# A change to a kernel

A Trainium2 kernel in raw Bass. Each change is traced through the code before it is run; then its result is given, and at the end why.

## The inputs

The reference program's inputs, by name, type and shape:

~~~text
x: float32 [64, 64, 256]
cond_256: float32 [64, 64]
L0_cond_norm_w: float32 [256, 64]
L0_cond_up_w: float32 [2048, 256]
L0_cond_down_w: float32 [256, 1024]
L1_cond_attn_gamma_w: float32 [256, 64]
L1_cond_attn_beta_w: float32 [256, 64]
L1_cond_W_q: float32 [256, 256]
L1_cond_W_k: float32 [256, 256]
L1_cond_W_v: float32 [256, 256]
L1_cond_W_o: float32 [256, 256]
L1_cond_attn_alpha_w: float32 [256, 64]
L1_cond_ffn_gamma_w: float32 [256, 64]
L1_cond_ffn_beta_w: float32 [256, 64]
L1_cond_gate_w: float32 [1024, 256]
L1_cond_hidden_w: float32 [1024, 256]
L1_cond_out_w: float32 [256, 1024]
L1_cond_out_b: float32 [256]
L1_cond_ffn_alpha_w: float32 [256, 64]
L2_cond_Wd: float32 [128, 256]
L2_cond_bd: float32 [128]
L2_cond_Wu: float32 [256, 128]
L2_cond_bu: float32 [256]
L2_cond_Wdd: float32 [32768, 64]
L2_cond_bdd: float32 [32768]
L2_cond_Wdu: float32 [32768, 64]
L2_cond_bdu: float32 [32768]
L3_cond_weight: float32 [256]
L3_cond_bias: float32 [256]
L3_cond_lin_w: float32 [256, 64]
L3_cond_lin_b: float32 [256]
~~~

## The kernel

This version passes the check below. Parts that the changes do not touch are left out, as marked.

~~~python
from contextlib import ExitStack
import concourse.bass as bass
from concourse import mybir
FP32 = mybir.dt.float32
FP32R = mybir.dt.float32r
BF16 = mybir.dt.bfloat16
ALU = mybir.AluOpType
ACT = mybir.ActivationFunctionType
AX = mybir.AxisListType
P = 128
B, L, D, C = 64, 64, 256, 64
T = B * L
DH = D // P
FF = 1024
FC = FF // P
HEADS, HD = 16, 16
BN = 128
# ... lines 18 to 28 left out
GT3, GB3 = 512, 512 // L
GEN_N = 2 * DH * BN
GEN_CALLS = P // 4
SLOT = GB3 * GEN_N
SPLITS = ((0, 0), (0, 1), (1, 0))
class Step:
    def __init__(self, t, k, n, turns=0):
        self.t, self.k, self.n, self.turns = t, k, n, turns
    def live(self, lag):
        return not isinstance(self.t, int) or 0 <= self.t - lag < self.n
    def first(self):
        return isinstance(self.t, int) and self.t == 0
    def last(self, lag):
        return isinstance(self.t, int) and self.t - lag == self.n - 1
    def first_tile(self, lag):
        return isinstance(self.t, int) and self.t == lag
    def at(self, lag):
        return self.t - lag if lag else self.t
    def turn(self, lag, ring):
        return (self.t - lag - self.slot(lag, ring)) // ring + 1
    def slot(self, lag, ring):
        return (self.k - lag) % ring
def pipeline(eng, n, lags, unroll, body, start=0, stop=None):
    first = max(unroll, lags + 1)
    turns = (n - first) // unroll
    for t in range(start, first):
        body(Step(t, t % unroll, n))
    if turns > 0:
        with eng.Fori(0, turns) as i:
            for k in range(first, first + unroll):
                body(Step(i * unroll + k, k % unroll, n, i))
    for t in range(first + max(turns, 0) * unroll, n + lags if stop is None else stop):
        body(Step(t, t % unroll, n))
def wait(eng, sem, count):
    if not isinstance(count, int) or count > 0:
        eng.wait_ge(sem, count)
def hold(eng, passed):
    eng.sem_inc(passed, 1)
def program(nc, io, out):
    with ExitStack() as ctx:
        def sb(name, shape, dt=FP32, c=ctx):
            return c.enter_context(nc.sbuf_tensor(name, shape, dt))
        bank = [ctx.enter_context(nc.psum_tensor(f"bank{i}", [P, 512], FP32)) for i in range(8)]
        core = dict(
# ... lines 73 to 75 left out
            ones=sb("ones", [P, P]),
            ident=sb("ident", [P, P]),
            ident_bf=sb("ident_bf", [P, P], BF16),
            vecs=sb("vecs", [P, 16]),
            rstd0=sb("rstd0", [P, T // P]),
            wscale=sb("wscale", [P, 4]),
# ... lines 82 to 85 left out
        core["mlp_sems"] = {n: ctx.enter_context(nc.semaphore("m_" + n)) for n in "xn_done h_done h_hi_done h_ready".split()}
# ... lines 87 to 95 left out
        adapter_w = nc.dram_tensor("adapter_w", [B, P * GEN_N], FP32, kind="Internal").ap()
        base_w = nc.dram_tensor("base_w", [2, P // 2 * GEN_N], FP32, kind="Internal").ap()
        slot_loaded = [ctx.enter_context(nc.semaphore(f"slot_loaded{i}")) for i in range(T // GT3)]
# ... lines 99 to 108 left out
V_OUTB, V_BD, V_BU, V_LNW, V_LNB, V_LINB, V_EVEN, V_ODD = 0, 2, 3, 5, 7, 9, 11, 12
def prologue(nc, io, core, bank, up, downq):
    NCH = 8
    CH = T // NCH
    UP = 2 * FF // 4
    x, cond, vecs, wscale = core["x"], core["cond"], core["vecs"], core["wscale"]
    with ExitStack() as c:
        def sb(name, shape, dt=FP32):
            return c.enter_context(nc.sbuf_tensor(name, shape, dt))
        def sem(name):
            return c.enter_context(nc.semaphore(name))
# ... lines 120 to 123 left out
        sq = core["stat"][:, 0:2 * DH * CH].rearrange("p (i h t) -> p i h t", i=2, h=DH)
        sq_sum = core["stat"][:, 2 * DH * CH:2 * (DH + 1) * CH].rearrange("p (i t) -> p i t", i=2)
# ... lines 126 to 135 left out
        def _(sp):
            sp.dma_start(cond_t[:], io["cond_t"]).then_inc(loaded_small, 16)
            sp.dma_start(cond_w[:], io["cond_w"]).then_inc(loaded_small, 16)
            sp.dma_start(vecs[:, 0:13], io["vecs"]).then_inc(loaded_small, 16)
# ... lines 140 to 147 left out
        def _(pool):
            nc.gpsimd.memset(core["ones"][:], 1.0).then_inc(pool_done, 1)
            for i in range(NCH):
# ... lines 151 to 153 left out
                nc.gpsimd.tensor_tensor(sq_sum[:, i % 2, :], sq[:, i % 2, 0, :], sq[:, i % 2, 1, :], ALU.add).then_inc(squares_summed, 1)
        @block.tensor
        def _(pe):
# ... lines 157 to 164 left out
            for i in range(NCH):
# ... lines 166 to 171 left out
                if i == 4:
                    pe.wait_ge(down_sum, 1)
                    nc.tensor.matmul(bank[3][:, 0:1], core["ones"][:], wscale[:, 0:1], start=True, stop=True).then_inc(down_total, 1)
        @block.scalar
        def _(act):
            for i in range(NCH):
# ... lines 178 to 180 left out
                nc.scalar.activation(sq[:, i % 2, :, :], x[:, :, i * CH:(i + 1) * CH], ACT.Square).then_inc(squares, 1)
# ... lines 182 to 184 left out
                if i == 3:
                    act.wait_ge(loaded_small, 64)
                    act.wait_ge(cond_ready, 1)
                    for h in range(DH):
                        nc.scalar.activation(cond[:, TAR, h, :], bank[1][:, (3 * DH + h) * B:(3 * DH + h + 1) * B], ACT.Tanh,
                                             bias=vecs[:, V_LINB + h:V_LINB + h + 1]).then_inc(act_step, 1)
# ... lines 191 to 193 left out
            nc.scalar.activation(core["rstd0"][:], bank[2][:, 0:T // P], ACT.Ln, scale=1.0 / D,
                                 bias=wscale[:, 3:4]).then_inc(act_step, 1)
            act.wait_ge(act_step, 3)
            nc.scalar.activation(core["rstd0"][:], core["rstd0"][:], ACT.Exp, scale=-0.5).then_inc(act_step, 1)
        @block.vector
        def _(ve):
# ... lines 200 to 221 left out
            nc.vector.tensor_reduce(wscale[:, 0:1], down_f[:], AX.X, ALU.add, apply_absolute_value=True).then_inc(down_sum, 1)
# ... lines 223 to 229 left out
def attention_rstd(nc, act, core, t):
    S = core["att_sems"]
    st = core["stat"][:, bass.ds(t * GT1, GT1)]
    nc.scalar.activation(st, st, ACT.Ln, scale=1.0 / D, bias=core["wscale"][:, 3:4]).then_inc(S["ln_done"], 1)
    act.wait_ge(S["ln_done"], t + 1)
    hold(act, S["passed"])
    nc.scalar.activation(st, st, ACT.Exp, scale=-0.5).then_inc(S["rstd_done"], 1)
def attention_input(nc, pool, core, t, k, part):
    x, cond, stat, h, S = core["x"], core["cond"], core["stat"], core["att_in"], core["att_sems"]
# ... lines 239 to 242 left out
    if part == 0:
        pool.wait_ge(S["rstd_done"], t + 1)
        wait(pool, S["h_ready"], t)
        nc.gpsimd.tensor_tensor(h[:], x[:, :, bass.ds(t * GT1, GT1)], stat[:, bass.ds(t * GT1, GT1)].unsqueeze(1).to_broadcast([P, DH, GT1]),
                                ALU.mult).then_inc(S["xn_done"], 1)
    elif part == 1:
        pool.wait_ge(S["xn_done"], 2 * t + 1)
        nc.gpsimd.tensor_tensor(hb, hb, of_batches(GAMMA1), ALU.mult).then_inc(S["xn_done"], 1)
        pool.wait_ge(S["xn_done"], 2 * t + 2)
        nc.gpsimd.tensor_tensor(hb, hb, of_batches(BETA1), ALU.add).then_inc(S["h_done"], 1)
    else:
        pool.wait_ge(S["h_hi_done"], t + 1)
        nc.gpsimd.tensor_tensor(lo, h[:], hi.bitcast(FP32), ALU.subtract).then_inc(S["h_ready"], 1)
def attention_input_high(nc, act, core, t, k):
    S = core["att_sems"]
    act.wait_ge(S["h_done"], t + 1)
    nc.scalar.activation(core["att_parts"][0][k], core["att_in"][:], ACT.Copy).then_inc(S["h_hi_done"], 1)
def layer0(nc, io, core, bank, up, downq):
    N = T // P
    BT = P // L
    x, cond, stat, wscale = core["x"], core["cond"], core["stat"], core["wscale"]
    WCH = W1 // N
    with ExitStack() as c:
        def sb(name, shape, dt=FP32):
            return c.enter_context(nc.sbuf_tensor(name, shape, dt))
        def sem(name):
            return c.enter_context(nc.semaphore(name))
# ... lines 270 to 277 left out
        sq, sq_sum = sb("sq0", [P, 2, DH, P]), sb("sq0_sum", [P, 2, P])
# ... lines 279 to 286 left out
        yt_ready, x_done, sq_done, ss_ready, ss_done = (sem("yt_ready"), sem("x_done"), sem("sq_done"),
# ... lines 288 to 290 left out
        passed, sq_sum_done = sem("passed"), sem("sq_sum_done")
        block = c.enter_context(nc.Block())
        @block.sync
        def _(sp):
            def body(s):
                wait(sp, w1_lo_done, s.at(3))
                sp.dma_start(stage[:, s.slot(0, 4), :], io["w1_t"][:, bass.ds(s.at(0) * WCH, WCH)]).then_inc(
# ... lines 298 to 300 left out
        def _(pool):
            def split_tile(s):
# ... lines 303 to 305 left out
                nc.gpsimd.tensor_tensor(xs[:, k].rearrange("p h (b l) -> p h b l", b=BT),
                                        x[:, :, bass.ds(t * P, P)].rearrange("p h (b l) -> p h b l", b=BT),
                                        cond[:, NORM, :, bass.ds(t * BT, BT)].unsqueeze(3).to_broadcast([P, DH, BT, L]),
                                        ALU.mult).then_inc(xs_done, 1)
# ... lines 310 to 314 left out
            def body(s):
# ... lines 316 to 322 left out
                if s.live(3):
                    k = s.slot(3, 2)
                    pool.wait_ge(sq_done, s.at(3) + 1)
                    wait(pool, ss_ready, s.at(4))
                    nc.gpsimd.tensor_tensor(sq_sum[:, k], sq[:, k, 0], sq[:, k, 1], ALU.add).then_inc(sq_sum_done, 1)
# ... lines 328 to 334 left out
        def _(pe):
# ... lines 336 to 348 left out
            def body(s):
# ... lines 350 to 360 left out
                if s.live(4):
                    pe.wait_ge(sq_sum_done, s.at(4) + 1)
                    wait(pe, ss_done, s.at(4))
                    nc.tensor.matmul(ss_ps, core["ones"][:], sq_sum[:, s.slot(4, 2), :], start=True, stop=True).then_inc(ss_ready, 1)
                if s.live(2):
                    pe.wait_ge(y_done, s.at(2) + 1)
                    wait(pe, x_done, s.at(2))
# ... lines 368 to 378 left out
        def _(act):
            nc.scalar.preload_act_table_set("gelu_and_others")
            def body(s):
# ... lines 382 to 385 left out
                if s.live(1):
                    act.wait_ge(small_step, 4 * s.at(1) + 4)
                    wait(act, q_done, s.at(2))
                    nc.scalar.activation(rounded[:, s.slot(1, 2)], h[:, s.slot(1, 2)], ACT.Copy, bias=ROUND,
                                         scale=small[:, s.slot(1, 4), 2:3]).then_inc(round_done, 1)
                if s.live(3):
                    act.wait_ge(x_done, s.at(3) + 1)
                    wait(act, sq_sum_done, s.at(4))
                    hold(act, passed)
                    nc.scalar.activation(sq[:, s.slot(3, 2)], x[:, :, bass.ds(s.at(3) * P, P)], ACT.Square).then_inc(sq_done, 1)
                for j in range(2):
                    if s.live(0):
# ... lines 398 to 400 left out
                        nc.scalar.activation(gelu[:, j, :], bank[2 * j + 1][:, :], ACT.Gelu,
                                             scale=core["rstd0"][:, bass.ds(s.at(0), 1)]).then_inc(gelu_done, 1)
                    if j == 0 and s.live(2):
                        act.wait_ge(y_ready, s.at(2) + 1)
                        wait(act, yt_ready, s.at(2))
                        nc.scalar.activation(y[:], y_ps, ACT.Copy,
                                             scale=small[:, s.slot(2, 4), 3:4]).then_inc(y_done, 1)
# ... lines 408 to 420 left out
        def _(ve):
            def body(s):
                if s.live(3):
                    t = s.at(3)
                    ve.wait_ge(yt_ready, t + 1)
                    xt = x[:, :, bass.ds(t * P, P)]
                    nc.vector.tensor_tensor(xt, xt, yt_ps, ALU.add).then_inc(x_done, 1)
# ... lines 428 to 431 left out
                if s.live(0):
                    t, k = s.at(0), s.slot(0, 2)
                    wait(ve, round_done, s.at(1))
                    for j in range(2):
                        ve.wait_ge(gelu_done, 2 * t + j + 1)
                        nc.vector.scalar_tensor_tensor(out=h[:, k, j * 512:(j + 1) * 512], in0=bank[2 * j][:, :],
                                                       scalar=core["rstd0"][:, bass.ds(t, 1)], in1=gelu[:, j, :],
                                                       op0=ALU.mult, op1=ALU.mult).then_inc(h_done, 1)
# ... lines 440 to 444 left out
                    nc.vector.tensor_scalar(m[:, 1:2], m[:, 0:1], 1e-5, 1.0 / 127.0, ALU.max, ALU.mult).then_inc(small_step, 1)
                    ve.wait_ge(small_step, 4 * t + 2)
                    nc.vector.reciprocal(m[:, 2:3], m[:, 1:2]).then_inc(small_step, 1)
                    nc.vector.tensor_scalar(m[:, 3:4], m[:, 0:1], 1e-5, wscale[:, 0:1], ALU.max, ALU.mult).then_inc(small_step, 1)
                if s.live(4):
                    ve.wait_ge(ss_ready, s.at(4) + 1)
                    nc.vector.tensor_copy(stat[:, bass.ds(s.at(4) * P, P)], ss_ps).then_inc(ss_done, 1)
            pipeline(ve, N, 4, 4, body)
def mlp_input(nc, pool, core, t, k, parts):
    x, cond, stat, h, S = core["x"], core["cond"], core["stat"], core["mlp_in"], core["mlp_sems"]
# ... lines 455 to 458 left out
    if 0 in parts:
        wait(pool, S["h_ready"], t)
        nc.gpsimd.tensor_tensor(h[:], x[:, :, bass.ds(t * GT3, GT3)], stat[:, bass.ds(t * GT3, GT3)].unsqueeze(1).to_broadcast([P, DH, GT3]),
                                ALU.mult).then_inc(S["xn_done"], 1)
    if 1 in parts:
        pool.wait_ge(S["xn_done"], 2 * t + 1)
        nc.gpsimd.tensor_tensor(hb, hb, of_batches(GAMMA2), ALU.mult).then_inc(S["xn_done"], 1)
    if 2 in parts:
        pool.wait_ge(S["xn_done"], 2 * t + 2)
        nc.gpsimd.tensor_tensor(hb, hb, of_batches(BETA2), ALU.add).then_inc(S["h_done"], 1)
    if 3 in parts:
        pool.wait_ge(S["h_hi_done"], t + 1)
        nc.gpsimd.tensor_tensor(lo[:], h[:], hi[:].bitcast(FP32), ALU.subtract).then_inc(S["h_ready"], 1)
def mlp_input_high(nc, act, core, t, k):
    S = core["mlp_sems"]
    act.wait_ge(S["h_done"], t + 1)
    nc.scalar.activation(core["mlp_parts"][0][k][:], core["mlp_in"][:], ACT.Copy).then_inc(S["h_hi_done"], 1)
def attention_to_end(nc, io, core, bank, keep, adapter_w, base_w, slot_loaded, out):
    GTA = GT1
# ... lines 478 to 481 left out
    GTS = GT3
    GBS = GTS // L
    NS = T // GTS
    LATE = 3
    x, cond, stat, vecs, wscale = core["x"], core["cond"], core["stat"], core["vecs"], core["wscale"]
    w1 = core["w1"]
    with ExitStack() as c:
        def sb(name, shape, dt=FP32, within=keep):
            return within.enter_context(nc.sbuf_tensor(name, shape, dt))
        def sem(name):
            return c.enter_context(nc.semaphore(name))
# ... lines 493 to 495 left out
        with ExitStack() as ca:
# ... lines 497 to 505 left out
            sq = sb("sq1", [P, DH, GTA], within=ca)
# ... lines 507 to 513 left out
        slots = weight_slots(core, own, gen_space)
# ... lines 515 to 524 left out
        S = {n: sem("m_" + n) for n in names} | core["mlp_sems"]
        hyper_loaded, base_copied, made_stored = ([sem(f"m_{n}{i}") for i in range(2)]
                                                  for n in ("hyper_loaded", "base_copied", "made_stored"))
        ending = adapter_and_norm(nc, core, bank, sb, sem, S, g, silu, ya, adapter_w, slots, slot_loaded, out)
# ... lines 529 to 533 left out
        def batches(ap):
            return ap.rearrange("p h (b l) -> p h b l", b=GBA)
# ... lines 536 to 543 left out
        def calls(s):
# ... lines 545 to 547 left out
            first, chunks = {0: (0, (5, 6, 7)), 1: (3, (0, 1, 3, 4, 5, 7)), 6: (29, (0, 2, 4)), 7: (32, ())}[t]
# ... lines 549 to 554 left out
        def _(sp):
# ... lines 556 to 561 left out
            def body(s):
                if s.live(0):
                    k = s.slot(0, 2)
                    wait(sp, S["gen_done"], s.at(1))
                    sp.dma_start(hyper[:, k].rearrange("p h n -> p (h n)"),
                                 io["gen_t"][:, bass.ds(s.at(0) * 2 * GEN_N, 2 * GEN_N)]).then_inc(hyper_loaded[k], 16)
                    wait(sp, made_stored[k], 32 * (s.turn(0, 2) - 1))
                    for half in range(2):
                        sp.dma_start(made[B * half:B * (half + 1), k].rearrange("p q n -> p (q n)"),
                                     base_w[half:half + 1, bass.ds(s.at(0) * 2 * GEN_N, 2 * GEN_N)].to_broadcast([B, 2 * GEN_N])).then_inc(
                                         base_copied[k], 16)
                if s.live(1):
                    k = s.slot(1, 2)
                    sp.wait_ge(S["gen_copied"], s.at(1) + 1)
# ... lines 576 to 581 left out
            for k in range(2):
                sp.wait_ge(made_stored[k], 32 * (GEN_CALLS // 2))
            for t in range(4):
                load_weights(sp, adapter_w, slots, slot_loaded, t)
            sp.wait_ge(S["xn_done"], 2 * NS)
# ... lines 587 to 589 left out
        def _(pool):
            def normalise(s, r):
                lag = lag_of(r)
                if s.live(lag):
# ... lines 594 to 596 left out
                    nc.gpsimd.tensor_tensor(pu, pu, rec[:, r % 2, :].unsqueeze(2).to_broadcast([P, 8, L]),
                                            ALU.mult).then_inc(A["norm_done"], 1)
            def residual(s):
                if s.live(4):
                    t = s.at(4)
                    xt = x[:, :, bass.ds(t * GTA, GTA)]
                    pool.wait_ge(A["ya_done"], t + 1)
                    hold(pool, A["passed"])
                    nc.gpsimd.tensor_tensor(xt, xt, ya1[:], ALU.add).then_inc(A["x_done"], 1)
            def attention_body(s):
# ... lines 607 to 618 left out
                if s.first_tile(2):
                    pool.wait_ge(A["base_loaded"], 32)
                    nc.gpsimd.tensor_scalar(delta_bias, delta_bias, 0.1, None, ALU.mult).then_inc(A["base_done"], 1)
                    pool.wait_ge(A["base_done"], 1)
                    nc.gpsimd.tensor_tensor(base, base, delta_bias, ALU.add).then_inc(A["base_done"], 1)
            def swiglu_body(s):
                if s.live(0):
                    t = s.at(0)
                    pool.wait_ge(A["x_done"], NA)
                    pool.wait_ge(A["ss_ln_done"], NA - LATE + 1 if s.last(0) else 2 * t + 2)
                    wait(pool, S["hidden_ready"], FC * s.at(1) if s.live(2) else 0)
                    hold(pool, S["passed"])
                    mlp_input(nc, pool, core, t, s.slot(0, 2), (0, 1, 2, 3))
            nc.gpsimd.memset(vs[:], 0.0).then_inc(A["v_cleared"], 1)
            pipeline(pool, NA, 5, 2, attention_body, stop=NA)
# ... lines 634 to 636 left out
            pool.wait_ge(A["x_done"], 2)
            pool.wait_ge(A["h_ready"], NA)
# ... lines 639 to 653 left out
            pipeline(pool, NS, 2, 2, swiglu_body, start=1)
            ending["gpsimd"](pool)
        @block.tensor
        def _(pe):
            def project(s, w, ps, out_ready):
                k = s.slot(1, 2)
                for m in range(2):
                    for n, (a, b) in enumerate(SPLITS):
                        for d in range(DH):
                            last = nc.tensor.matmul(ps[:, m * GTA:(m + 1) * GTA],
                                                    w1[a][:, w + d * D + m * P:w + d * D + (m + 1) * P], ha[b][k][:, d, :],
# ... lines 665 to 672 left out
            def keys(s):
                if s.live(1):
                    pe.wait_ge(A["h_ready"], s.at(1) + 1)
                    wait(pe, A["k_done"], s.at(2) + 1 if s.live(2) else 0)
                    project(s, W1_K, bank[0], "k_ready")
            def values(s):
# ... lines 679 to 682 left out
                for pair in range(2):
                    for n, (a, b) in enumerate(SPLITS):
                        for d in range(DH):
                            last = nc.tensor.matmul(bank[1][:, pair * D:(pair + 1) * D], ha[a][k][:, d, pair * P:(pair + 1) * P],
                                                    w1[b][:, W1_V + d * D:W1_V + (d + 1) * D],
                                                    start=n == d == 0, stop=n == 2 and d == DH - 1)
                last.then_inc(A["v_ready"], 1)
            def scores(s, two):
# ... lines 691 to 697 left out
                for pair in range(2):
                    for m in range(2):
                        at = (pair * 2 + m) * P
                        for member in range(2):
                            b = pair * 2 + member
                            for r in (2 * two, 2 * two + 1):
                                rows = slice(32 * r, 32 * r + 32)
                                last = nc.tensor.matmul(bank[2 + r % 2][L * member:L * (member + 1), at:at + P],
                                                        qs[rows, k, m, b * L:(b + 1) * L],
# ... lines 707 to 709 left out
            def transposes(s, r):
# ... lines 711 to 714 left out
                pe.wait_ge(A["norm_done"], u + 1)
# ... lines 716 to 719 left out
            def weighted_values(s):
# ... lines 721 to 727 left out
                for pair in range(2):
                    for m in range(2):
                        for member in range(2):
                            b = pair * 2 + member
                            for j in range(UNITS):
                                head = (m * 4 + j) * 32
                                last = nc.tensor.matmul(o_ps[32 * j:32 * j + 32, m, b * L:(b + 1) * L],
                                                        vs[:, k, b, head:head + 32],
                                                        pt[:, k, j, pair * 2 + m, member * L:(member + 1) * L],
                                                        start=True, stop=True)
                last.then_inc(A["pv_ready"], 1)
            def squares(t):
                pe.wait_ge(A["sq_done"], t + 1)
                pe.wait_ge(A["ya_done"], t + 1)
                for d in range(DH):
                    last = nc.tensor.matmul(bank[7][:, 0:GTA], core["ones"][:], sq[:, d, :], start=d == 0, stop=d == DH - 1)
                last.then_inc(A["ss_ready"], 1)
            def output(s):
                if s.live(4):
                    pe.wait_ge(A["ot_done"], s.at(4) + 1)
                    wait(pe, A["ss_done"], s.at(5) + 1 if s.live(5) else 0)
                    for m in range(DH):
                        for n, (a, b) in enumerate(SPLITS):
                            for d in range(2):
                                last = nc.tensor.matmul(bank[7][:, m * GTA:(m + 1) * GTA],
                                                        w1[a][:, W1_O + d * D + m * P:W1_O + d * D + (m + 1) * P], ot[b][:, d, :],
# ... lines 754 to 769 left out
            def hidden_chunk(s, f):
                if not s.live(1):
                    return
                k, u = s.slot(1, 2), s.at(1) * FC + f
                if f == 0:
                    pe.wait_ge(S["h_ready"], s.at(1) + 1)
                wait(pe, S["g_done"], u - 1 if s.live(2) or f >= 2 else 0)
# ... lines 777 to 783 left out
            def out_chunk(s, f, lag):
                if not s.live(lag):
                    return
                pe.wait_ge(S["g_ready"], s.at(lag) * FC + f + 1)
                if f == 0:
                    wait(pe, S["ya_done"], DH * s.at(lag))
                for m in range(DH):
                    for n, (a, b) in enumerate(SPLITS):
                        at = W1_OUT + f * D + m * P
                        last = nc.tensor.matmul(bank[5 + m][:, :], w1[a][:, at:at + P], gs[b][:, f % 2, :],
                                                start=f == n == 0, stop=f == FC - 1 and n == 2)
                last.then_inc(S["g_used"], 1)
            def generate(s, f):
                if not s.live(1) or f not in calls(s):
                    return
                turn, first = calls(s)[f]
                k = first % 2
# ... lines 801 to 804 left out
                pe.wait_ge(hyper_loaded[k], 16 * uses_before(turn, first) + 16)
                wait(pe, S["gen_copied"], call_number(turn, first))
# ... lines 807 to 813 left out
            def swiglu_body(s, start=0):
                for f in range(start, FC):
                    hidden_chunk(s, f)
                    generate(s, f)
                    out_chunk(s, (f - 1) % FC, 1 if f else 2)
            pipeline(pe, NA, 5, 2, attention_body, stop=NA + 1)
# ... lines 820 to 824 left out
            transposes(d1, 3)
            weighted_values(d1)
            scores(d1, 1)
            pe.wait_ge(A["k_done"], NA)
            pe.wait_ge(A["v_low_done"], NA)
            pe.wait_ge(A["v_high_done"], NA)
            hidden_chunk(s1, 0)
            transposes(d1, 0)
            transposes(d1, 1)
            squares(NA - 3)
            pe.wait_ge(A["sub_done"], NA * UNITS)
            hidden_chunk(s1, 1)
            transposes(d2, 2)
            transposes(d2, 3)
            output(d2)
            weighted_values(d2)
            hidden_chunk(s1, 2)
            pe.wait_ge(A["pt_done"], NA * UNITS)
            out_chunk(s1, 0, 1)
            squares(NA - 2)
            out_chunk(s1, 1, 1)
            hidden_chunk(s1, 3)
            output(d3)
            out_chunk(s1, 2, 1)
            hidden_chunk(s1, 4)
# ... lines 850 to 856 stand in the diff
            nc.scalar.preload_act_table_set("natural_log_exp_and_others")
            def exponentials(s, r):
                if s.live(2):
                    u = s.at(2) * UNITS + r
                    act.wait_ge(A["sub_done"], u + 1)
                    nc.scalar.activation(p[:, r, :], p[:, r, :], ACT.Exp, scale=SCALE).then_inc(A["exp_done"], 1)
            def take_transposed(s, r):
                lag = lag_of(r)
                if s.live(lag):
                    u = s.at(lag) * UNITS + r
                    act.wait_ge(A["pt_ready"], u + 1)
                    if r == 0:
                        wait(act, A["pv_ready"], s.at(lag) - 1)
                    nc.scalar.activation(pt[:, s.slot(lag, 2), r], bank[5 + r % 2][:, :].rearrange("p (n q) -> p n q", n=4),
                                         ACT.Copy).then_inc(A["pt_done"], 1)
            def rstd(s):
                if s.live(5):
                    st = stat[:, bass.ds(s.at(5) * GTA, GTA)]
                    act.wait_ge(A["ss_ready"], s.at(5) + 1)
                    hold(act, A["passed"])
                    nc.scalar.activation(st, bank[7][:, 0:GTA], ACT.Ln, scale=1.0 / D, bias=wscale[:, 3:4]).then_inc(A["ss_done"], 1)
                    act.wait_ge(A["ss_done"], s.at(5) + 1)
                    hold(act, A["passed"])
                    nc.scalar.activation(st, st, ACT.Exp, scale=-0.5).then_inc(A["ss_ln_done"], 1)
            def keep_squares(t):
                act.wait_ge(A["ss_ready"], t + 1)
                nc.scalar.activation(stat[:, t * GTA:(t + 1) * GTA], bank[7][:, 0:GTA], ACT.Copy).then_inc(A["ss_done"], 1)
            def late_rstd():
                st = stat[:, (NA - LATE) * GTA:T]
                nc.scalar.preload_act_table_set("natural_log_exp_and_others")
                act.wait_ge(A["ss_done"], NA)
                nc.scalar.activation(st, st, ACT.Ln, scale=1.0 / D, bias=wscale[:, 3:4]).then_inc(A["ss_done"], 1)
                act.wait_ge(A["ss_done"], NA + 1)
                nc.scalar.activation(st, st, ACT.Exp, scale=-0.5).then_inc(A["ss_ln_done"], 1)
# ... lines 891 to 897 left out
            def take_keys(s):
                if s.live(1):
                    act.wait_ge(A["k_ready"], s.at(1) + 1)
                    wait(act, A["s_ready"], UNITS * (s.at(1) - 1) if s.live(3) else 0)
                    for parity in range(2):
                        ins = nc.scalar.activation(ks[:, s.slot(1, 2)].rearrange("p c b e k -> p (c b) e k")[:, :, parity, :],
                                                   bank[0][:, :].rearrange("p (a k) -> p a k", k=L), ACT.Copy,
                                                   scale=vecs[:, V_EVEN + parity:V_EVEN + parity + 1])
# ... lines 906 to 915 left out
            def square(s):
                if s.live(4):
                    act.wait_ge(A["x_done"], s.at(4) + 1)
                    wait(act, A["ss_ready"], s.at(4))
                    hold(act, A["passed"])
                    nc.scalar.activation(sq[:], x[:, :, bass.ds(s.at(4) * GTA, GTA)], ACT.Square).then_inc(A["sq_done"], 1)
            def attention_body(s):
                rstd(s)
                if s.live(0) and not s.first():
# ... lines 925 to 930 left out
                if s.live(0) and not s.first():
# ... lines 932 to 941 left out
            def gate(s, f):
                u = s.at(1) * FC + f
                act.wait_ge(S["gate_ready"], u + 1)
                wait(act, S["g_done"], u - 1 if s.live(2) or f >= 2 else 0)
                nc.scalar.activation(silu[:, f % 2, :], bank[2 * (f % 2)][:, :], ACT.Silu).then_inc(S["silu_done"], 1)
            def gated_high(s, f):
                u = s.at(1) * FC + f
                act.wait_ge(S["g_done"], u + 1)
                wait(act, S["g_used"], u - 1 if s.live(2) or f >= 2 else 0)
                nc.scalar.activation(gs[0][:, f % 2, :], g[:, f % 2, :], ACT.Copy).then_inc(S["g_hi_done"], 1)
            def swiglu_body(s, start=0):
                for f in range(start, FC):
                    if s.live(1):
                        gate(s, f)
                        gated_high(s, f)
                    if f == 3 and s.live(0):
                        wait(act, S["hidden_ready"], FC * s.at(1) if s.live(2) else 0)
                        mlp_input_high(nc, act, core, s.at(0), s.slot(0, 2))
                    if f == 5 and s.first_tile(2):
                        late_rstd()
            act.wait_ge(A["v_cleared"], 1)
            pipeline(act, NA, 5, 2, attention_body, stop=NA + 1)
# ... lines 964 to 998 left out
            swiglu_body(s1, 5)
            pipeline(act, NS, 2, 2, swiglu_body, start=2)
            ending["scalar"](act)
        @block.vector
        def _(ve):
            def maxima(s, r):
                if s.live(2):
# ... lines 1006 to 1012 left out
                    nc.vector.tensor_tensor(p[:, r, :].rearrange("p (a k) -> p a k", a=8), sc,
                                            mx[:, r % 2, :].unsqueeze(2).to_broadcast([P, 8, L]),
                                            ALU.subtract).then_inc(A["sub_done"], 1)
            def sums(s, r):
                lag = lag_of(r)
                if s.live(lag):
# ... lines 1019 to 1021 left out
                    nc.vector.tensor_reduce(rsum[:, r % 2, :], p[:, r, :].rearrange("p (a k) -> p a k", a=8), AX.X,
                                            ALU.add).then_inc(A["sum_done"], 1)
                    ve.wait_ge(A["sum_done"], u + 1)
                    wait(ve, A["norm_done"], u - 1)
# ... lines 1026 to 1037 left out
            def scaled_output(s):
                if s.live(4):
                    t = s.at(4)
                    ve.wait_ge(A["o_ready"], t + 1)
                    wait(ve, A["x_done"], t)
                    nc.vector.tensor_tensor(batches(ya1[:]), batches(bank[7][:, :].rearrange("p (h t) -> p h t", h=DH)),
                                            of_batches(ALPHA1, t), ALU.mult).then_inc(A["ya_done"], 1)
# ... lines 1045 to 1056 left out
            def gated(s, f):
                u = s.at(1) * FC + f
# ... lines 1059 to 1061 left out
                nc.vector.tensor_tensor(g[:, f % 2, :], bank[2 * (f % 2) + 1][:, :], silu[:, f % 2, :],
                                        ALU.mult).then_inc(S["g_done"], 1)
# ... lines 1064 to 1066 left out
            def swiglu_body(s, start=0):
                for f in range(start, FC):
                    if f == 1 and s.live(2):
                        t = s.at(2)
                        ve.wait_ge(S["g_used"], FC * t + FC)
                        wait(ve, S["x_done"], t)
                        for m in range(DH):
                            nc.vector.scalar_tensor_tensor(out=ya[:, m, :].rearrange("p (b l) -> p b l", b=GBS),
                                                           in0=bank[5 + m][:, :].rearrange("p (b l) -> p b l", b=GBS),
                                                           scalar=vecs[:, V_OUTB + m:V_OUTB + m + 1],
                                                           in1=cond[:, ALPHA2, m, bass.ds(t * GBS, GBS)].unsqueeze(2).to_broadcast([P, GBS, L]),
                                                           op0=ALU.add, op1=ALU.mult).then_inc(S["ya_done"], 1)
                    if s.live(1):
                        gated(s, f)
                    if s.live(1) and f in calls(s):
                        turn, first = calls(s)[f]
                        k = first % 2
                        ve.wait_ge(S["gen_done"], call_number(turn, first) + 1)
                        ve.wait_ge(base_copied[k], 32 * uses_before(turn, first) + 32)
                        for chunk, ps in enumerate((bank[4], bank[7])):
                            ins = nc.vector.tensor_tensor(made[:, k, chunk, :], made[:, k, chunk, :], ps[:, :], ALU.add)
                        ins.then_inc(S["gen_copied"], 1)
                    if f == 3 and s.live(2):
                        t = s.at(2)
                        ve.wait_ge(S["ya_done"], 2 * t + 2)
                        xt = x[:, :, bass.ds(t * GTS, GTS)]
                        nc.vector.tensor_tensor(xt, xt, ya[:], ALU.add).then_inc(S["x_done"], 1)
            ve.wait_ge(A["v_cleared"], 1)
            pipeline(ve, NA, 5, 2, attention_body, stop=NA + 1)
            ve.wait_ge(S["cond_loaded"], 16)
            nc.vector.tensor_scalar(scaled[:], factors[:], 0.1, None, ALU.mult).then_inc(S["factors_ready"], 1)
            attention_body(d1)
            sums(d2, 2)
            output_low(d2)
            sums(d2, 3)
            gated(s1, 0)
            scaled_output(d2)
            gated(s1, 1)
            output_low(d3)
            gated(s1, 2)
            gated(s1, 3)
# ... lines 1108 to 1114 stand in the diff
        b = t * GB3 + part * GB3 // 2
# ... lines 1116 to 1122 stand in the diff
    sums = sb("sums", [P, 2, GT3])
    x_sum, sq_sum = sums[:, 0], sums[:, 1]
    gain, shift = sb("gain", [P, DH]), sb("shift", [P, DH, B])
    names = ("down_ready inner_done up_ready x_done x_sum_done mean_ready xc_done sq_done sq_sum_done var_ready ln_done rstd_done "
# ... lines 1127 to 1161 stand in the diff
                t = s.at(1)
# ... lines 1163 to 1220 stand in the diff
            lnb, lnw = (vecs[:, v + m:v + m + 1] for v in (V_LNB, V_LNW))
            nc.gpsimd.tensor_scalar(shift[:, m, :], cond[:, TAR, m, :], lnb, lnw, ALU.add, ALU.mult).then_inc(S["prep"], 1)
# ... lines 1223 to 1261 stand in the diff
        n, k = w.shape
        return w.T.reshape(k // P, P, n).transpose(1, 0, 2)
    def flat(w):
        return w.reshape(P, -1)
    def col(v):
        return v.reshape(-1, P).T
    x = np.asarray(a["x"]).reshape(T, D)
    g = {k: np.asarray(v) for k, v in a.items()}
    parity = (np.arange(P) // HD) % 2
    io = {
        "x_t": t_halves(x),
        "cond_t": g["cond_256"].T,
        "cond_w": np.concatenate([g[n].T for n in (
            "L0_cond_norm_w", "L1_cond_attn_gamma_w", "L1_cond_attn_beta_w", "L1_cond_attn_alpha_w",
            "L1_cond_ffn_gamma_w", "L1_cond_ffn_beta_w", "L1_cond_ffn_alpha_w", "L3_cond_lin_w")], axis=1),
        "vecs": np.concatenate([col(g["L1_cond_out_b"]), col(g["L2_cond_bd"]), col(g["L2_cond_bu"]),
                                col(g["L3_cond_weight"]), col(g["L3_cond_bias"]), col(g["L3_cond_lin_b"]),
                                np.stack([parity == 0, parity == 1], 1).astype(np.float32)], axis=1),
        "ident": np.eye(P, dtype=np.float32),
        "up_t": t_halves(g["L0_cond_up_w"]),
        "down_t": flat(t_halves(g["L0_cond_down_w"])),
        "w1_t": np.concatenate([flat(t_halves(g["L1_cond_" + n])) for n in (
            "W_q", "W_k", "W_v", "W_o", "gate_w", "hidden_w", "out_w")], axis=1),
    }
    def by_row(down, up, *trail):
        down, up = g["L2_cond_" + down].reshape((BN, DH, P) + trail), g["L2_cond_" + up].reshape((DH, P, BN) + trail)
        rest = tuple(range(3, 3 + len(trail)))
        return np.stack([down.transpose((2, 1, 0) + rest), up.transpose((2, 0, 1) + rest)], axis=1)
    delta = by_row("Wdd", "Wdu", C).reshape(2, GEN_CALLS, 2, GEN_N, C)
# ... lines 1291 to 1294 left out
def kernel(**inputs):
# ... lines 1296 to 1300 left out
    out = nc.dram_tensor("out", [P, DH, T], FP32, kind="ExternalOutput").ap()
# ... lines 1302 to 1304 left out
    return got.transpose(2, 1, 0).reshape(B, L, D)
~~~

## The check

Each version is built for the chip and then run in the instruction-level simulator with its race detector on. The run must end, and the outputs must be finite and agree with the reference within bounds. A version can fail by a data race, a semaphore race, a deadlock, NaN or inf, wrong values, a read of memory that it has not written, or a refusal by the build. The simulator fills memory that was never written with NaN and refuses most reads of bytes that still belong to an earlier tile. The race detector takes semaphore waits and drains, with what follows from them, as order. Queue order serves between TensorE's matmuls and transposes, except in the row-tile case below; on another engine it does not order a compute instruction's write after an earlier compute instruction's read, whatever the distance. It also counts as data races, when nothing orders them, two engines on one PSUM bank and 32-partition quadrant, reads included; two matmuls from different row tiles of one tiling mode into one bank and quadrant; and two Pool instructions in which different Q7 cores both read or both write the same 16 partitions, the cores being counted from each operand's start partition. A wait on an engine's compute instruction covers its earlier compute instructions. Most reads of SBUF or PSUM bytes last written under another tensor's name are refused, padding included.

## Change 1, to the kernel above

~~~diff
--- before.py
+++ after.py
@@ -850,7 +850,9 @@
             out_chunk(s1, 3, 1)
             squares(NA - 1)
             swiglu_body(s1, 5)
-            pipeline(pe, NS, 2, 2, swiglu_body, start=2)
+            pipeline(pe, NS, 2, 2, swiglu_body, start=2, stop=NS + 1)
+            ending["first_down"](pe)
+            swiglu_body(Step(NS + 1, 1, NS))
             ending["tensor"](pe)
         @block.scalar
         def _(act):
@@ -1108,7 +1110,9 @@
             scaled_output(d3)
             gated(s1, 4)
             swiglu_body(s1, 5)
-            pipeline(ve, NS, 2, 2, swiglu_body, start=2)
+            pipeline(ve, NS, 2, 2, swiglu_body, start=2, stop=NS + 1)
+            ending["first_relu"](ve)
+            swiglu_body(Step(NS + 1, 1, NS))
             ending["vector"](ve)
 def load_weights(sp, adapter_w, slots, slot_loaded, t):
     for part in range(2):
@@ -1116,7 +1120,9 @@
         sp.dma_start(slots[t][part].rearrange("p (b n) -> p b n", n=GEN_N),
                      adapter_w[b:b + GB3 // 2, :].rearrange("b (r n) -> r b n", r=P)).then_inc(slot_loaded[t], 16)
 def adapter_and_norm(nc, core, bank, sb, sem, swiglu, g, silu, ya, adapter_w, slots, slot_loaded, out):
-    N = T // GT3
+    TILES = T // GT3
+    PIECES = [(t, t * GT3, GT3) for t in range(TILES - 1)] + [(TILES - 1, T - GT3 + i * GT3 // 2, GT3 // 2) for i in range(2)]
+    N = len(PIECES)
     x, vecs, cond, wscale = core["x"], core["vecs"], core["cond"], core["wscale"]
     inner, log_var = core["mlp_in"][:, 0], core["mlp_in"][:, 1]
     xc, sq = (silu, g), ya
@@ -1127,35 +1133,61 @@
              "norm_done out_done stored prep").split()
     S = {n: sem("d_" + n) for n in names}
     down_ps, up_ps, mean_ps, var_ps, rstd_ps = bank[4], (bank[7], bank[0]), bank[1], bank[2], (bank[3], bank[5])
+    def piece(t, m):
+        _, at, width = PIECES[t]
+        return x[:, m, at:at + width]
+    def width(t):
+        return PIECES[t][2]
+    def batches(t):
+        _, at, w = PIECES[t]
+        return [(b, (b * L - at)) for b in range(at // L, (at + w) // L)]
+    def by_batch(ap, t):
+        return ap.rearrange("p (b l) -> p b l", l=L)
     def weight(t, b, which, half, col):
+        tile, b = PIECES[t][0], b % GB3
         at = (b % (GB3 // 2)) * GEN_N + (which * DH + half) * BN + 64 * col
-        return slots[t][b // (GB3 // 2)][:, at:at + 64]
+        return slots[tile][b // (GB3 // 2)][:, at:at + 64]
     def sync_program(sp):
-        for t in range(5, N):
+        for t in range(5, TILES):
             sp.wait_ge(S["down_ready"], 2 * t - 9)
             load_weights(sp, adapter_w, slots, slot_loaded, t)
     def scalar_program(act):
         nc.scalar.preload_act_table_set("natural_log_exp_and_others")
         def body(s):
             if s.live(2):
-                t, k = s.at(2), s.slot(2, 2)
+                t, k, w = s.at(2), s.slot(2, 2), width(s.at(2))
                 wait(act, S["sq_sum_done"], t)
                 for m in range(DH):
                     act.wait_ge(S["xc_done"], DH * t + m + 1)
-                    nc.scalar.activation(sq[:, m], xc[k][:, m], ACT.Square).then_inc(S["sq_done"], 1)
+                    nc.scalar.activation(sq[:, m, 0:w], xc[k][:, m, 0:w], ACT.Square).then_inc(S["sq_done"], 1)
                 act.wait_ge(S["var_ready"], t + 1)
                 wait(act, S["norm_done"], DH * (t - 1))
-                nc.scalar.activation(log_var, var_ps[:, :], ACT.Ln, scale=1.0 / D, bias=wscale[:, 2:3]).then_inc(S["ln_done"], 1)
+                nc.scalar.activation(log_var[:, 0:w], var_ps[:, 0:w], ACT.Ln, scale=1.0 / D, bias=wscale[:, 2:3]).then_inc(S["ln_done"], 1)
                 act.wait_ge(S["ln_done"], t + 1)
-                nc.scalar.activation(rstd_ps[k][:, :], log_var, ACT.Exp, scale=-0.5).then_inc(S["rstd_done"], 1)
+                nc.scalar.activation(rstd_ps[k][:, 0:w], log_var[:, 0:w], ACT.Exp, scale=-0.5).then_inc(S["rstd_done"], 1)
             if s.live(3):
+                t = s.at(3)
+                _, at, w = PIECES[t]
                 for m in range(DH):
-                    act.wait_ge(S["out_done"], DH * s.at(3) + m + 1)
-                    act.dma_start(out[:, m, bass.ds(s.at(3) * GT3, GT3)], x[:, m, bass.ds(s.at(3) * GT3, GT3)]).then_inc(S["stored"], 16)
-        act.wait_ge(swiglu["ya_done"], DH * N)
+                    act.wait_ge(S["out_done"], DH * t + m + 1)
+                    act.dma_start(out[:, m, at:at + w], piece(t, m)).then_inc(S["stored"], 16)
+        act.wait_ge(swiglu["ya_done"], DH * TILES)
         act.wait_ge(S["prep"], 6)
         pipeline(act, N, 3, N, body)
         act.wait_ge(S["stored"], 16 * DH * N)
+    def down(pe, t):
+        pe.wait_ge(slot_loaded[PIECES[t][0]], 32)
+        pe.wait_ge(swiglu["x_done"], PIECES[t][0] + 1)
+        wait(pe, S["inner_done"], t)
+        for b, at in batches(t):
+            for d in range(DH):
+                for col in range(2):
+                    last = nc.tensor.matmul(down_ps[64 * col:64 * col + 64, at:at + L], weight(t, b, 0, d, col),
+                                            x[:, d, b * L:(b + 1) * L], start=d == 0, stop=d == DH - 1)
+        last.then_inc(S["down_ready"], 1)
+    def first_down(pe):
+        pe.wait_ge(swiglu["gen_copied"], GEN_CALLS)
+        down(pe, 0)
     def tensor_program(pe):
         def body(s):
             if s.live(1):
@@ -1163,58 +1195,46 @@
                 pe.wait_ge(S["inner_done"], t + 1)
                 wait(pe, S["x_done"], DH * t)
                 for m in range(DH):
-                    for b in range(GB3):
+                    for b, at in batches(t):
                         for col in range(2):
-                            last = nc.tensor.matmul(up_ps[m][64 * col:64 * col + 64, b * L:(b + 1) * L], weight(t, b, 1, m, col),
-                                                    inner[:, b * L:(b + 1) * L], start=True, stop=True)
+                            last = nc.tensor.matmul(up_ps[m][64 * col:64 * col + 64, at:at + L], weight(t, b, 1, m, col),
+                                                    inner[:, at:at + L], start=True, stop=True)
                 last.then_inc(S["up_ready"], 1)
             if s.live(0):
-                t = s.at(0)
-                pe.wait_ge(slot_loaded[t], 32)
-                pe.wait_ge(swiglu["x_done"], t + 1)
-                wait(pe, S["inner_done"], t)
-                for b in range(GB3):
-                    at = t * GT3 + b * L
-                    for d in range(DH):
-                        for col in range(2):
-                            last = nc.tensor.matmul(down_ps[64 * col:64 * col + 64, b * L:(b + 1) * L], weight(t, b, 0, d, col),
-                                                    x[:, d, at:at + L], start=d == 0, stop=d == DH - 1)
-                last.then_inc(S["down_ready"], 1)
+                down(pe, s.at(0))
             if s.live(2):
-                t = s.at(2)
+                t, w = s.at(2), width(s.at(2))
                 pe.wait_ge(S["sq_sum_done"], t + 1)
                 wait(pe, S["ln_done"], t)
-                nc.tensor.matmul(var_ps[:, :], core["ones"][:], sq_sum, start=True, stop=True).then_inc(S["var_ready"], 1)
+                nc.tensor.matmul(var_ps[:, 0:w], core["ones"][:], sq_sum[:, 0:w], start=True, stop=True).then_inc(S["var_ready"], 1)
             if s.live(1):
-                t = s.at(1)
+                t, w = s.at(1), width(s.at(1))
                 pe.wait_ge(S["x_sum_done"], t + 1)
                 wait(pe, S["xc_done"], DH * t)
-                nc.tensor.matmul(mean_ps[:, :], core["ones"][:], x_sum, start=True, stop=True).then_inc(S["mean_ready"], 1)
-        pe.wait_ge(swiglu["gen_copied"], GEN_CALLS)
-        pe.wait_ge(swiglu["g_done"], N * FC)
-        pipeline(pe, N, 2, N, body)
+                nc.tensor.matmul(mean_ps[:, 0:w], core["ones"][:], x_sum[:, 0:w], start=True, stop=True).then_inc(S["mean_ready"], 1)
+        pe.wait_ge(swiglu["g_done"], TILES * FC)
+        pipeline(pe, N, 2, N, body, start=1)
     def gpsimd_program(pool):
         def body(s):
             if s.live(2):
-                t = s.at(2)
+                t, w = s.at(2), width(s.at(2))
                 pool.wait_ge(S["sq_done"], DH * (t + 1))
                 wait(pool, S["var_ready"], t)
-                nc.gpsimd.tensor_tensor(sq_sum, sq[:, 0, :], sq[:, 1, :], ALU.add).then_inc(S["sq_sum_done"], 1)
+                nc.gpsimd.tensor_tensor(sq_sum[:, 0:w], sq[:, 0, 0:w], sq[:, 1, 0:w], ALU.add).then_inc(S["sq_sum_done"], 1)
             if s.live(1):
-                t = s.at(1)
+                t, w = s.at(1), width(s.at(1))
                 pool.wait_ge(S["x_done"], DH * (t + 1))
                 wait(pool, S["mean_ready"], t)
-                nc.gpsimd.tensor_tensor(x_sum, x[:, 0, bass.ds(t * GT3, GT3)], x[:, 1, bass.ds(t * GT3, GT3)],
-                                        ALU.add).then_inc(S["x_sum_done"], 1)
+                nc.gpsimd.tensor_tensor(x_sum[:, 0:w], piece(t, 0), piece(t, 1), ALU.add).then_inc(S["x_sum_done"], 1)
             if s.live(3):
-                t, k = s.at(3), s.slot(3, 2)
+                t, k, w = s.at(3), s.slot(3, 2), width(s.at(3))
+                first, count = batches(t)[0][0], w // L
                 for m in range(DH):
                     pool.wait_ge(S["norm_done"], DH * t + m + 1)
-                    nc.gpsimd.tensor_tensor(x[:, m, bass.ds(t * GT3, GT3)].rearrange("p (b l) -> p b l", b=GB3),
-                                            xc[k][:, m, :].rearrange("p (b l) -> p b l", b=GB3),
-                                            shift[:, m, bass.ds(t * GB3, GB3)].unsqueeze(2).to_broadcast([P, GB3, L]),
+                    nc.gpsimd.tensor_tensor(by_batch(piece(t, m), t), by_batch(xc[k][:, m, 0:w], t),
+                                            shift[:, m, first:first + count].unsqueeze(2).to_broadcast([P, count, L]),
                                             ALU.add).then_inc(S["out_done"], 1)
-        pool.wait_ge(swiglu["g_used"], N * FC)
+        pool.wait_ge(swiglu["g_used"], TILES * FC)
         nc.gpsimd.memset(wscale[:, 2:3], LN_EPS).then_inc(S["prep"], 1)
         nc.gpsimd.tensor_tensor(gain[:], vecs[:, V_LNW:V_LNW + DH], vecs[:, V_LNW:V_LNW + DH], ALU.mult).then_inc(S["prep"], 1)
         for m in range(DH):
@@ -1223,39 +1243,42 @@
             pool.wait_ge(S["prep"], 3 + 2 * m)
             nc.gpsimd.tensor_scalar(shift[:, m, :], shift[:, m, :], lnb, None, ALU.add).then_inc(S["prep"], 1)
         pipeline(pool, N, 3, N, body)
+    def relu(ve, t):
+        w = width(t)
+        ve.wait_ge(S["down_ready"], t + 1)
+        wait(ve, S["up_ready"], t)
+        nc.vector.tensor_scalar(inner[:, 0:w], down_ps[:, 0:w], vecs[:, V_BD:V_BD + 1], 0.0, ALU.add,
+                                ALU.max).then_inc(S["inner_done"], 1)
+    def first_relu(ve):
+        ve.wait_ge(swiglu["h_ready"], TILES)
+        relu(ve, 0)
     def vector_program(ve):
         def body(s):
             if s.live(1):
-                t = s.at(1)
+                t, w = s.at(1), width(s.at(1))
                 for m in range(DH):
-                    xt = x[:, m, bass.ds(t * GT3, GT3)]
                     ve.wait_ge(S["up_ready"], t + 1)
-                    nc.vector.scalar_tensor_tensor(out=xt, in0=up_ps[m][:, :], scalar=vecs[:, V_BU + m:V_BU + m + 1],
-                                                   in1=xt, op0=ALU.add, op1=ALU.add).then_inc(S["x_done"], 1)
+                    nc.vector.scalar_tensor_tensor(out=piece(t, m), in0=up_ps[m][:, 0:w], scalar=vecs[:, V_BU + m:V_BU + m + 1],
+                                                   in1=piece(t, m), op0=ALU.add, op1=ALU.add).then_inc(S["x_done"], 1)
             if s.live(3):
-                t, k = s.at(3), s.slot(3, 2)
+                t, k, w = s.at(3), s.slot(3, 2), width(s.at(3))
                 ve.wait_ge(S["rstd_done"], t + 1)
                 for m in range(DH):
-                    nc.vector.scalar_tensor_tensor(out=xc[k][:, m, :], in0=xc[k][:, m, :], scalar=gain[:, m:m + 1],
-                                                   in1=rstd_ps[k][:, :], op0=ALU.mult, op1=ALU.mult).then_inc(S["norm_done"], 1)
+                    nc.vector.scalar_tensor_tensor(out=xc[k][:, m, 0:w], in0=xc[k][:, m, 0:w], scalar=gain[:, m:m + 1],
+                                                   in1=rstd_ps[k][:, 0:w], op0=ALU.mult, op1=ALU.mult).then_inc(S["norm_done"], 1)
             if s.live(0):
-                t = s.at(0)
-                ve.wait_ge(S["down_ready"], t + 1)
-                wait(ve, S["up_ready"], t)
-                nc.vector.tensor_scalar(inner, down_ps[:, :], vecs[:, V_BD:V_BD + 1], 0.0, ALU.add,
-                                        ALU.max).then_inc(S["inner_done"], 1)
+                relu(ve, s.at(0))
             if s.live(1):
-                t, k = s.at(1), s.slot(1, 2)
+                t, k, w = s.at(1), s.slot(1, 2), width(s.at(1))
                 ve.wait_ge(S["mean_ready"], t + 1)
                 wait(ve, S["out_done"], DH * (t - 1))
                 for m in range(DH):
-                    nc.vector.scalar_tensor_tensor(out=xc[k][:, m, :], in0=mean_ps[:, :], scalar=-1.0 / D,
-                                                   in1=x[:, m, bass.ds(t * GT3, GT3)], op0=ALU.mult,
-                                                   op1=ALU.add).then_inc(S["xc_done"], 1)
-        ve.wait_ge(swiglu["h_ready"], N)
+                    nc.vector.scalar_tensor_tensor(out=xc[k][:, m, 0:w], in0=mean_ps[:, 0:w], scalar=-1.0 / D,
+                                                   in1=piece(t, m), op0=ALU.mult, op1=ALU.add).then_inc(S["xc_done"], 1)
         ve.wait_ge(S["prep"], 6)
-        pipeline(ve, N, 3, N, body)
-    return dict(sync=sync_program, scalar=scalar_program, tensor=tensor_program, gpsimd=gpsimd_program, vector=vector_program)
+        pipeline(ve, N, 3, N, body, start=1)
+    return dict(sync=sync_program, scalar=scalar_program, tensor=tensor_program, gpsimd=gpsimd_program, vector=vector_program,
+                first_down=first_down, first_relu=first_relu)
 def layouts(a):
     import numpy as np
     def t_halves(w):
~~~

### Trace

1. Hunks in order.
 - PE tail: the swiglu pipeline stops after step NS; `first_down` runs, then step NS+1 by hand.
 - DVE tail: the same with `first_relu`.
 - `adapter_and_norm` head: TILES = 8; PIECES has seven widths of 512 and two of 256, so N = 9.
 - Helpers `piece`, `width`, `batches`, `by_batch`; `weight` indexes slots by tile.
 - `sync_program` runs to TILES.
 - ACT: square, Ln and Exp sliced to w; `rstd_ps` (banks 3, 5), `log_var`, output DMA.
 - PE: `down` factored out (bank 4), up in banks 7 and 0, mean in bank 1, var in bank 2; the pipeline starts at 1.
 - Pool: `sq_sum`, `x_sum`, shift add, sliced to w.
 - DVE: `relu` factored out, residual, norm, centring in `xc` = (silu, g); the pipeline starts at 1.

2. Early first_down: can PE or DVE wait in a circle? Step 8 has s.at(1) = 7, so all hidden chunks of tile 7 and out chunks 0 to 6 precede `first_down`. It waits for `gen_copied` 32, `slot_loaded[0]` 32 and `swiglu["x_done"]` 1. Calls for t = 6 start at 29 with three chunks (29, 30, 31) and t = 7 has none, so DVE reaches 32 before its own tail. Slot 0 is loaded after `made_stored` reaches its final count, which needs nothing from step 9. DVE then waits for `down_ready` 1, which PE posts without DVE's step 9. PE's step 9 has only `out_chunk(s, 7, 2)` at f = 0, fed by tile 7's gated chunks, which DVE issued before `first_relu`. No cycle appears.

3. Bank 4 and `inner` under the early call: is either still in use? Swiglu gate banks are 0 and 2, its hidden operand is read from `bank[2 * (f % 2) + 1]` (1 and 3), out is in 5 and 6, generation in 4 and 7. `gen_copied` 32 covers DVE's last reads of bank 4. `inner` is `mlp_in[:, 0]`; `ve.wait_ge(swiglu["h_ready"], TILES)` covers the Pool reads, and through Pool's wait on `h_hi_done` the ACT read. That closes it.

4. Slot 5's load: `sp.wait_ge(S["down_ready"], 2 * t - 9)` asks for 1 at t = 5. That count used to follow all swiglu matmuls; now it precedes the last out chunk, which reads `w1[a][:, W1_OUT + 7 * D ...]`. Whether slot 5 lies on those bytes depends on `weight_slots`, which is left out. No verdict rests on it.

5. Piece geometry: piece 7 is at 3584, batches 56 to 59, offsets 0 to 192; piece 8 is at 3840, batches 60 to 63, offsets 0 to 192. `b % GB3` gives 0..3 and 4..7, so halves 0 and 1 of slots[7]. `slot_loaded[7]` exists. Widths 256 match 4 × 64 on every operand. The d loop of each batch finishes before the next batch's `start`, and the two `col` values lie in different quadrants, so the flags agree with the PSUM rules.

6. The loop with N = 9. `pipeline(ve, N, 3, N, body, start=1)` has unroll = 9 and first = max(9, 4) = 9. The prefix loop runs t = 1..8 with k = t % 9 = t. turns = 0. The tail runs t = 9, 10, 11 with k = `t % unroll` = 0, 1, 2. Liveness and `at` use t: at t = 9, lag 1 is piece 8, lag 2 is piece 7, lag 3 is piece 6. PE starting at 1 skips only down(0), and DVE skips only relu(0); at t = 0 no other lag is live. This part closes.

7. Ring slots use k, not t: `return (self.k - lag) % ring`. Does the ring of two stay consistent across t = 8 to 9? With the earlier N = 8 the reset of k was by an even number, so parity survived. With 9 it is odd:
 - t = 7, DVE centring, piece 6: (7 − 1) % 2 = 0, writes xc[0].
 - t = 8, ACT, piece 6: (8 − 2) % 2 = 0, reads xc[0], writes rstd in bank 3.
 - t = 8, DVE centring, piece 7: (8 − 1) % 2 = 1, writes xc[1] columns 0:256.
 - t = 9, DVE norm, piece 6: k = 0, (0 − 3) % 2 = 1, so it reads and writes xc[1] and reads `rstd_ps[1]`, bank 5.
 - t = 9, ACT, piece 7: (0 − 2) % 2 = 0, reads xc[0], not xc[1].
 - t = 9, Pool, piece 6: slot 1.
 - t = 9, DVE centring, piece 8: (0 − 1) % 2 = 1, overwrites xc[1].
 Piece 6 is therefore normalised from xc[1], which holds piece 7 in columns 0:256 and piece 5's leftovers in 256:512, with piece 5's rstd (ACT at t = 7 wrote bank 5). The data are wrong on every schedule.

8. Is that norm at least ordered after the write it now meets? DVE's centring of piece 7 posts `xc_done` 15 and 16 at the end of t = 8. At t = 9 DVE first waits `up_ready` 9. PE's up for piece 8 waits `inner_done` 9 and `x_done` 16; both DVE instructions stand before the centring of piece 7. The earlier PE mean for piece 7 waits only `xc_done` 14. The two residual instructions follow, then `ve.wait_ge(S["rstd_done"], t + 1)` with t = 6, count 7. ACT posts that at its t = 8, having waited `xc_done` 14 and `var_ready` 7. Nothing in this chain covers `xc_done` 15 or 16.

9. The norm of piece 6 thus reads xc[1][:, m, 0:512] after a write by the same engine with no semaphore between. The Trainium skill's VectorE page says the drain between operations does not make a same-engine read after write safe. The detector takes only waits and drains as order here, so this pair is a data race, a write against a read and then a write against a write.

10. More overlap follows. ACT's Square of piece 7 at t = 9 reads xc[0] after waiting for `xc_done` 15; the producer it waits for wrote xc[1], so the guard names another buffer. Norm of piece 7 at t = 10 uses (1 − 3) % 2 = 0, matching ACT's misdirected slot, while the true centred piece 7 has been overwritten. PE has no slot call, so it is unaffected.

11. Remaining places: Pool `sums` slices are single buffers, guarded by `mean_ready` and `var_ready`; output DMAs total 2 × 9 and the final wait is `16 * DH * N`, N = 9, consistent. Banks 7 and 0 are guarded by `gen_copied` and `g_done` 64, and bank 5 by `ya_done` 16. Prep counts are unchanged.

12. Weighing: the odd unroll breaks the two-slot ring at t = 9. It yields an unordered DVE access pair on xc[1] and also wrong values for pieces 6 and 7. The race is met during the run, before outputs are compared, and does not depend on the left-out slot layout. Slot 5's early load may be a second race, undecided. Forecast: a data race first, with wrong values as the alternative.

Verdict before the run: it fails with a data race (chance of passing: 3 in 100).

### Result

The version failed with a data race.

~~~text
RaceCondition: Single-core race (core 0)
READ(g) without proper synchronization with prior op WRITE(g) which is DVE instruction #893, but this READ is only synchronized with DVE instructions through #892.
Prior Instruction I-7984 : DVE TensorScalarPtr wait:S[d_out_done]>=12 out=[dt.float32@g_set:[[1024, 128], [1, 256]]] in=[dt.float32@bank1_set:[[512, 128], [1, 256]], -0.00390625, dt.float32@x_sb_set+3584:[[8192, 128], [1, 256]]] op0=AluOpType.mult reverse0=False op1=AluOpType.add reverse1=False apply_transpose=False is_tensor_scalar_addr=False is_scalar_tensor_tensor=True is_tensor_tensor_scan=False negate_second_output=False  update:S[d_xc_done]++1
Current Instruction I-7991 : DVE TensorScalarPtr wait:S[d_rstd_done]>=7 out=[dt.float32@g_set:[[1024, 128], [1, 512]]] in=[dt.float32@g_set:[[1024, 128], [1, 512]], dt.float32@gain_set:[[2, 128], [1, 1]], dt.float32@bank5_set:[[512, 128], [1, 512]]] op0=AluOpType.mult reverse0=False op1=AluOpType.mult reverse1=False apply_transpose=False is_tensor_scalar_addr=False is_scalar_tensor_tensor=True is_tensor_tensor_scan=False negate_second_output=False  update:S[d_norm_done]++1
~~~

## Trying a fix

Steps 7 to 9 found it: I-7991 is the norm of piece 6 (`d_rstd_done` 7) on `g`, `xc[1]`, and bank 5; I-7984 is piece 7's centring, from `x_sb_set+3584`. A repair needs an even unroll wherever `slot` is called: ACT, Pool and DVE.

~~~diff
--- before.py
+++ after.py
@@ -1174,5 +1174,5 @@
         act.wait_ge(swiglu["ya_done"], DH * TILES)
         act.wait_ge(S["prep"], 6)
-        pipeline(act, N, 3, N, body)
+        pipeline(act, N, 3, N + N % 2, body)
         act.wait_ge(S["stored"], 16 * DH * N)
     def down(pe, t):
@@ -1243,5 +1243,5 @@
             pool.wait_ge(S["prep"], 3 + 2 * m)
             nc.gpsimd.tensor_scalar(shift[:, m, :], shift[:, m, :], lnb, None, ALU.add).then_inc(S["prep"], 1)
-        pipeline(pool, N, 3, N, body)
+        pipeline(pool, N, 3, N + N % 2, body)
     def relu(ve, t):
         w = width(t)
@@ -1277,5 +1277,5 @@
                                                    in1=piece(t, m), op0=ALU.mult, op1=ALU.add).then_inc(S["xc_done"], 1)
         ve.wait_ge(S["prep"], 6)
-        pipeline(ve, N, 3, N, body, start=1)
+        pipeline(ve, N, 3, N + N % 2, body, start=1)
     return dict(sync=sync_program, scalar=scalar_program, tensor=tensor_program, gpsimd=gpsimd_program, vector=vector_program,
                 first_down=first_down, first_relu=first_relu)
~~~

With unroll 10, `turns` stays below one, steps run to 9 with k = t, then 10 and 11 with k = 0 and 1. Parity holds, and `live` still ends at N = 9. Slot 5's load from step 4 precedes piece 5's `down`, hence the reported norm, and raised no race there. The remaining risk is the unrun tail on 256 columns, whose counts and widths agree. Chance of passing: 91 in 100.

The patched version passed the check.

The run confirms that an even unroll on ACT, Pool and DVE removes the reported access and that the outputs then agree. It tested the three edits together, none alone; a chip run was not made. An even unroll is one repair and not the only one: a slot taken from the piece number, or an unroll of at least 12, with which no step wraps, would also keep one buffer for a piece. The patch cures the fault: `slot` again names one buffer for a piece's producer and consumers. No wait was added, and the early `first_down` and the two half pieces stay. PE's `pipeline(pe, N, 2, N, body, start=1)` calls no `slot` and needs no mending.

## Why change 1 failed

A two-slot ring indexed through `t % unroll` keeps its parity across the wrap only if the unroll is even; this follows from `return (self.k - lag) % ring`. Eight pieces, and so an unroll of eight, protected these lines before the change.

The rule that queue order does not serve on DVE comes from the check. A chip would be harmed: the buffer and rstd are the wrong piece's under any ordering (not run).

The trace in hindsight. Step 7 decided it by evaluating `slot` at k = 0 after the odd unroll, and steps 8 and 9 found the pair and the missing `xc_done` 15. The result settles that the first failure is the unordered access on `g`, not the value comparison.

Step 4's doubt rested on the left-out `weight_slots`. The patched version keeps that early `down_ready` 1 and passed, so the check finds no race there; nothing about a chip follows. Step 11's guard of bank 0 by `g_done` rests on a left-out DVE wait for ACT's silu.

To carry over. When a change alters the unroll of a pipeline, here through the number of pieces, and steps run past the wrap, see whether each ring's size divides the unroll. Where it does not, evaluate `t % unroll` and the slot index across the wrap, for producer and consumer on each engine.
